# A change to a kernel

A Trainium2 kernel in raw Bass. Each change is traced through the code before it is run; then its result is given, and at the end why.

## The inputs

From the reference program:

~~~python
kernel_name = 'mk_gnn_resnorm_d4_gnn_r64_590b6a'
~~~

The reference program's inputs, by name, type and shape:

~~~text
x: float32 [50000, 256]
src: int32 [25000]
dst: int32 [25000]
edge_type_16: int32 [25000]
edge_type_24: int32 [25000]
edge_weight: float32 [25000]
L0_gnn_W: float32 [256, 512]
L0_gnn_gamma: float32 [256]
L0_gnn_beta: float32 [256]
L1_gnn_W1: float32 [16, 64, 4, 4]
L1_gnn_root1: float32 [256, 256]
L1_gnn_bias1: float32 [256]
L1_gnn_W2: float32 [16, 64, 4, 4]
L1_gnn_root2: float32 [256, 256]
L1_gnn_bias2: float32 [256]
L2_gnn_relation_emb: float32 [24, 256]
L2_gnn_fc_w: float32 [256, 512]
L2_gnn_fc_b: float32 [256]
L3_gnn_W1: float32 [256, 256]
L3_gnn_b1: float32 [256]
L3_gnn_W2: float32 [256, 256]
L3_gnn_b2: float32 [256]
~~~

## The kernel

This version passes the check below. Parts that the changes do not touch are left out, as marked.

~~~python
from contextlib import ExitStack
import math
import numpy as np
import concourse.bass as bass
from concourse import mybir
F32 = mybir.dt.float32
BF16 = mybir.dt.bfloat16
F16 = mybir.dt.float16
I32 = mybir.dt.int32
ALU = mybir.AluOpType
ACT = mybir.ActivationFunctionType
AX = mybir.AxisListType
P = 128
N_NODES, D, N_EDGES = 50000, 256, 25000
TILES = -(-N_NODES // P)
ROWS = TILES * P
RING = 8
HOP, OCT = 16, 8
ALL_ROWS = ROWS + HOP * P
PAIRS = RING // 2
EP, EC = P, 196
NO_NODE = TILES * P
MAIN = TILES + 1
# ... lines 24 to 27 left out
ROW = D + 2 * R2
GROUP = 32
CHUNK_RING = 8
CHUNK_SLOTS = 24
CHUNKS = -(-(N_EDGES // P + R1 + 1) // CHUNK_SLOTS) * CHUNK_SLOTS
MESSAGES = CHUNKS * P
EPS = 1e-5
FAR = 1 << 20
DST_BATCHES, DST_IN_TABLES = 26, 18
DST_BEFORE = DST_BATCHES + DST_IN_TABLES
SCATTERS_LATER = EC - DST_BEFORE
EMPTY = 1 << 16
RECORD_ROW = 1024
HOPS_FIXED = -(-TILES // HOP) - 1
# ... lines 42 to 47 stand in the diff
OTHER, NODE, KIND, WEIGHT, MESSAGE = range(5)
FIELDS = 5
LOAD, STORE, LAST = range(3)
class Graph:
    def __init__(self, sb, name, shares):
        self.meta = sb(f"{name}_meta", [P, ITEMS, FIELDS], F32)
        self.keep = sb(f"{name}_keep", [P, ITEMS], F32)
        if shares:
            self.first = sb(f"{name}_first", [P, ITEMS], F32)
            self.share = sb(f"{name}_share", [P, ITEMS], F32)
        self.table = sb(f"{name}_table", [1, 3, ITEMS], I32)
        self.groups = sb(f"{name}_groups", [1, 1], I32)
    def prepare(self, sb, name):
        self.buckets = {k: sb(f"{name}_{k}", [P, TILES + 1], I32 if k.startswith("int") else F32)
                        for k in ("count", "end", "base", "seed", "int", "int2")}
class Relations:
    def __init__(self, sb):
        self.index = sb("rel_index", [P, CHUNKS], I32)
        self.kind = sb("rel_kind", [1, CHUNKS], I32)
class Edges:
    def __init__(self, sb):
        self.records = sb("dst_records", [EP, EC, FIELDS], F32)
        self.places = sb("places", [EP, 2, EC], I32)
class Phase:
    def __init__(self, nc, name):
        self.nc, self.name, self.sems, self.ctx = nc, name, [], ExitStack()
# ... lines 74 to 82 left out
    def sb(self, name, shape, dt):
        return self.ctx.enter_context(self.nc.sbuf_tensor(f"{self.name}_{name}", shape, dt))
    def ps(self, name, shape, dt=F32):
        return self.ctx.enter_context(self.nc.psum_tensor(f"{self.name}_ps_{name}", shape, dt))
# ... lines 87 to 95 left out
class Landing:
    def __init__(self, sb, name, size=CHUNK_SLOTS * D):
        self.rows = sb(f"landing_{name}", [P, size], F32)
# ... lines 99 to 102 left out
def load_groups(eng, graph):
    return eng.value_load(graph.groups[0:1, 0:1], min_val=-(-TILES // RING), max_val=-(-MAX_ITEMS // RING))
def move_tiles(sp, graph, s, tiles, source, result, target, later=(), lead=0):
# ... lines 106 to 111 left out
    def load(stream, row, slot, used=None):
        buffer, origin, loaded, done, _ = stream
# ... lines 114 to 120 left out
    for slot in range(RING):
        sp.sem_inc(s["stored"][slot], 16)
    groups = load_groups(sp, graph)
    for stream in streams:
        for ahead in range(0, stream[4], RING):
# ... lines 126 to 142 left out
    for slot in range(RING):
# ... lines 144 to 148 left out
def gather_rows(pool, graph, s, index, gathered, source, extra=0, field=OTHER, count=N_NODES, between=None, wide=False, clear=False):
# ... lines 150 to 152 left out
        for slot in range(RING):
# ... lines 154 to 160 left out
        both = slice(slot, slot + 2)
# ... lines 162 to 167 left out
    groups = load_hops(pool, graph) * 2 if wide else load_groups(pool, graph)
    for pair in range(fixed * PAIRS):
        if pair >= PAIRS:
            pool.wait_ge(s[s["g_last"]], pair * 2 + 2 - RING)
        for item in (2 * pair, 2 * pair + 1):
# ... lines 173 to 189 left out
def ring_sems(ph, x_done, g_done="g_done", residual=False):
    s = {k: ph.sem(k) for k in ("zeroed", "out_ready", "passed", "index_copied")}
    s["in_x"] = [ph.sem(f"in_x{k}") for k in range(RING)]
    s["in_g"] = [ph.pool_dma_sem(f"in_g{k}") for k in range(PAIRS)]
    s["stored"] = [ph.sem(f"stored{k}") for k in range(RING)]
    if residual:
        s["in_res"] = [ph.sem(f"in_res{k}") for k in range(RING)]
        s["res_done"] = ph.sem("res_done")
    s["name"], s["x_done"], s["g_last"], s["ready_from"] = ph.name, x_done, g_done, 0
    return s
class Chain:
    def __init__(self, eng, sem):
        self.eng, self.sem, self.count = eng, sem, 0
    def step(self, instruction):
        self.count += 1
        instruction.then_inc(self.sem, 1)
        self.eng.wait_ge(self.sem, self.count)
class Scatter:
    LISTS = 20
    def __init__(self, pool, sems, target, place, source):
        self.pool, self.sems, self.target, self.place, self.source, self.sent = pool, sems, target, place, source, 0
# ... lines 211 to 214 left out
        self.pool.indirect_dma_start(self.target, bass.IndirectOffsetOnAxis(ap=self.place[:, column:column + 1], axis=0),
                                     self.source(column), None).then_inc(self.sems[part % 2], 16)
# ... lines 217 to 222 left out
class Constants:
    def __init__(self, sb):
        self.iota16 = sb("iota16", [P, TILES + 1], F16)
        self.iota = sb("iota", [P, TILES + 1], F32)
        self.item_id = sb("item_id", [P, ITEM_CHUNKS], F32)
        self.spare_i = sb("spare_i", [P, ITEM_CHUNKS], I32)
        self.spare = sb("spare", [P, ITEM_CHUNKS], F32)
        self.ones_row = sb("ones_row", [P, TILES + 1], F32)
        self.zero_row = sb("zero_row", [P, TILES + 1], BF16)
        self.ones = sb("ones", [P, P], F32)
        self.ones_b = sb("ones_b", [P, P], BF16)
        self.zeros_b = sb("zeros_b", [P, P], BF16)
        self.ident = sb("ident", [P, P], F32)
        self.ident_b = sb("ident_b", [P, P], BF16)
        self.before = sb("before", [P, P], BF16)
        self.not_before = sb("not_before", [P, P], BF16)
def make_constants(nc, c):
    with Phase(nc, "const") as ph:
        made, numbered, spared = ph.sem("made"), ph.sem("numbered"), ph.sem("spared")
# ... lines 242 to 269 left out
class Tables:
    KEEP = 3
    def __init__(self, ph, junk):
        self.ints = ph.sb("ints", [P, 2, 3, ITEM_CHUNKS], I32)
        self.vals = ph.sb("vals", [P, 2, 4, ITEM_CHUNKS], F32)
        self.tile_id = ph.sb("tile_id", [P, 2, ITEM_CHUNKS], F32)
        self.base, self.end, self.tmp, self.tmp2, self.main, self.tile = (
            ph.sb(k, [P, ITEM_CHUNKS], F32) for k in ("base", "end", "tmp", "tmp2", "main", "tile"))
        self.junk = junk
        self.gi = ph.sb("gi", [P, 2], I32)
    def make(self, dve, c, graphs, chain):
# ... lines 281 to 324 left out
    def turn(self, nc, sp, graphs, item_rows, s_rows, s_table):
# ... lines 326 to 341 left out
def sort_edges(nc, c, arrays, graphs, relations, edges, item_records, item_rows, w, parts, a):
# ... lines 343 to 345 left out
    RELATIONS = R1 + 1
    assert EC % BATCH == 0
    with Phase(nc, "sort") as ph:
# ... lines 349 to 351 left out
        spread = ph.sb("in_relation", [P, RELATIONS * EC], F32)
# ... lines 353 to 391 left out
        s_hot, s_hist, s_start = ph.sem("hot"), ph.sem("hist"), ph.sem("start")
# ... lines 393 to 402 left out
        with nc.Block() as block:
# ... lines 404 to 561 left out
            def _(act):
# ... lines 563 to 570 left out
                def clip(column):
# ... lines 572 to 577 left out
                    act.activation(chunk_hot[:, column % BATCH, :], chunk_far[:, k, :], ACT.Relu,
                                   scale=minus_named[:, column:column + 1], bias=named[:, column:column + 1]).then_inc(s_near, 1)
# ... lines 580 to 586 left out
            def _(pool):
                pads = graphs[0].meta
                pool.memset(pads[:, :, NODE:WEIGHT], -1.0)
                pool.memset(pads[:, :, WEIGHT], 0.0).then_inc(s_empty, 1)
# ... lines 591 to 602 left out
                        records.send(batch * BATCH + q)
                    if batch < DST_BATCHES:
                        by_dst.send(by_dst.sent)
                records.finish()
                by_dst.finish()
                assert by_dst.sent == DST_BEFORE
def pass_wait(eng, s, sem, value):
    eng.wait_ge(sem, value)
    eng.sem_inc(s["passed"], 1)
def one_hot(dve, c, graph, out, item, weight, sem):
# ... lines 613 to 624 stand in the diff
        eng.wait_ge(sem, self.number + 1)
    def wait_items(self, eng, sem):
        eng.wait_ge(sem, self.item + 2)
class WidePair(Pair):
    def __init__(self, group, n):
        super().__init__(group * 2, n)
        self.wide = 2 * n % HOP
        self.wide_lap = group + n // RING
    def each_wide(self):
        return [(self.item + q, self.slot + q, self.wide + q) for q in range(2)]
def keep_busy(pe, c, spare, n):
    for _ in range(n):
        pe.matmul(spare, c.ones_b[:], c.zero_row[:], start=True, stop=True)
def run_pairs(eng, graph, steps):
    groups = load_groups(eng, graph)
    for n in range(-max(ahead for _, ahead in steps), 0):
        for step, ahead in steps:
            if n + ahead >= 0:
                step(Pair(0, n + ahead))
    with eng.Fori(0, groups) as g:
# ... lines 645 to 650 stand in the diff
        for step, ahead in steps:
            if n + ahead >= 0:
                step(WidePair(0, n + ahead))
    with eng.Fori(0, hops) as g:
        for n in range(RING):
            for step, ahead in steps:
                step(WidePair(g, n + ahead))
class Norm:
    def __init__(self, ph, name, eps, slots=RING):
        self.sum, self.minus_mean, self.squares, self.sd, self.scale, self.bias = (
            ph.sb(f"{name}_{k}", [P, slots], F32) for k in ("sum", "minus_mean", "squares", "sd", "scale", "bias"))
        self.junk_slots = 2 if slots == RING else 4
        self.junk = ph.sb(f"{name}_junk", [P, self.junk_slots, D], F32)
        self.centred, self.squared, self.rooted, self.scaled, self.shifted = (
            ph.sem(f"{name}_{k}") for k in ("centred", "squared", "rooted", "scaled", "shifted"))
        self.eps = eps
    def centre(self, dve, pair):
        dve.tensor_scalar(self.minus_mean[:, pair.both], self.sum[:, pair.both], -1.0 / D, None, ALU.mult)\
            .then_inc(self.centred, 1)
    def square(self, act, pair, values):
        pair.wait(act, self.centred)
        for q, (j, k) in enumerate(pair.each()):
            if self.junk_slots == 4 and q >= 4:
                act.wait_ge(self.squared, j - 3)
            act.activation(self.junk[:, k % self.junk_slots, :], values[:, k, :], ACT.Square, bias=self.minus_mean[:, k:k + 1],
                           accum_out=self.squares[:, k:k + 1]).then_inc(self.squared, 1)
    def spread(self, act, pair, values):
        self.square(act, pair, values)
        pair.wait_items(act, self.squared)
        act.activation(self.sd[:, pair.both], self.squares[:, pair.both], ACT.Sqrt, scale=1.0 / D, bias=self.eps[:])\
            .then_inc(self.rooted, 1)
    def invert(self, dve, pair):
        pair.wait(dve, self.rooted)
        dve.reciprocal(self.scale[:, pair.both], self.sd[:, pair.both]).then_inc(self.scaled, 1)
    def shift(self, dve, pair):
        pair.wait(dve, self.scaled)
        dve.tensor_tensor(self.bias[:, pair.both], self.minus_mean[:, pair.both], self.scale[:, pair.both], ALU.mult)\
            .then_inc(self.shifted, 1)
    def apply(self, act, s, pair, result, values, scale=None, done=None):
        pass_wait(act, s, self.shifted, pair.number + 1)
        for _, k in pair.each():
            act.wait_ge(s["stored"][k], (pair.lap + 1) * 16)
            act.activation(result[:, k, 0:D], values[:, k, :], ACT.Identity,
# ... lines 694 to 700 stand in the diff
        spare = unused[:].rearrange("p i f -> p (i f)")
        scaled, shifted = (spare[:, n * RING * D:(n + 1) * RING * D].rearrange("p (k d) -> p k d", d=D) for n in range(2))
        both = ph.sb("both", [P, HOP, 2 * D], F32)
        x, x_t = both[:, :, 0:D], both[:, :, D:2 * D]
        index = ph.sb("index", [P, RING, 1], I32)
        hot = ph.sb("hot", [P, RING, P], F32)
        ps_a = [ph.ps(f"a{k}", [P, 2 * D])[:, 0:D] for k in range(2)]
        ps_b = [ph.ps(f"b{k}", [P, 2 * D])[:, 0:D] for k in range(4)]
        s = ring_sems(ph, "summed", "a_done")
        for k in ("made", "a_done", "acc", "b_done", "products", "scaled", "shifted", "summed", "cleared", "rest_cleared"):
# ... lines 711 to 714 left out
        with nc.Block() as block:
            @block.sync
            def _(sp):
# ... lines 718 to 721 left out
                def load(row, slot):
                    sp.dma_start(both[:, slot, :], x_both[bass.ds(row, P), :]).then_inc(in_both[slot], 16)
# ... lines 724 to 727 left out
                for slot in range(RING):
                    sp.sem_inc(s["stored"][slot], 16)
                hops = load_hops(sp, graph)
                with sp.Fori(0, hops) as g:
                    for half in range(2):
# ... lines 733 to 735 left out
                        for k in range(RING):
                            sp.wait_ge(s["summed"], first + (k + 1))
                            load(next_rows[k], half * RING + k)
                            sp.wait_ge(s["out_ready"], first + (k + 1))
                            sp.dma_start(x_out[bass.ds(rows[k], P), :], result[:, k, :]).then_inc(s["stored"][k], 16)
                for slot in range(RING):
                    sp.wait_ge(s["stored"][slot], (hops * 2 + 1) * 16)
                    sp.sem_inc(s["passed"], 1)
                for slot in range(HOP):
                    sp.wait_ge(in_both[slot], (hops + 1) * 16)
                    sp.sem_inc(s["passed"], 1)
            @block.gpsimd
# ... lines 748 to 754 stand in the diff
                assert by_dst.sent == SCATTERS_LATER
            @block.vector
            def _(dve):
                def make(pair):
                    for j, k in pair.each():
                        one_hot(dve, c, graph, hot[:, k, :], j, graph.meta[:, bass.ds(j, 1), WEIGHT], s["made"])
                def accumulate(pair):
                    for j, k in pair.each():
                        pass_wait(dve, s, s["a_done"], j + 1)
                        dve.wait_ge(s["acc"], j + 1)
                        dve.scalar_tensor_tensor(agg_t[:, k, :], agg_t[:, (k - 1) % RING, :],
                                                 graph.keep[:, bass.ds(j, 1)], ps_a[k % 2], ALU.mult, ALU.add)\
                            .then_inc(s["acc"], 1)
                        one_hot(dve, c, graph, hot[:, (k + 2) % RING, :], j + 2, graph.meta[:, bass.ds(j + 2, 1), WEIGHT],
                                s["made"])
                def centre_inner(pair):
                    pair.wait_items(dve, s["products"])
                    inner.centre(dve, pair)
                def combine(pair):
# ... lines 774 to 776 left out
                    pair.wait(dve, inner.scaled)
# ... lines 778 to 781 left out
                    for j, k, m in pair.each_wide():
                        pass_wait(dve, s, in_both[m], (pair.wide_lap + 1) * 16)
                        dve.wait_ge(s["shifted"], j + 1)
                        dve.scalar_tensor_tensor(summed[:, k, :], shifted[:, k, :], 0.0, x[:, m, :], ALU.max, ALU.add,
                                                 accum_out=outer.sum[:, k:k + 1]).then_inc(s["summed"], 1)
                def centre_outer(pair):
                    pair.wait_items(dve, s["summed"])
                    outer.centre(dve, pair)
                dve.memset(agg_t[:, RING - 1, :], 0.0).then_inc(s["zeroed"], 1)
# ... lines 791 to 794 left out
                dve.sem_inc(s["acc"], 1)
# ... lines 796 to 799 left out
            def _(act):
                def take(pair):
                    for j, k in pair.each():
                        act.wait_ge(s["b_done"], j + 1)
# ... lines 804 to 809 left out
            def _(pe):
                def gather_sum(pair):
# ... lines 812 to 818 left out
                def product(pair):
# ... lines 820 to 830 left out
def count_edges_and_message(nc, c, graphs, all_node_rows, relations, records, name, blocks, x_in, messages, landing):
# ... lines 832 to 839 left out
    graph, node_rows = graphs[1], all_node_rows[1]
    assert FAST % P == 0 and FIRST_LOOK + 2 * FAST_GROUPS <= PAIRS_ALL
    with Phase(nc, name) as ph:
        R = CHUNK_RING
        wide = ph.sb("wide", [P, 2, R1, P], F32)
        gathered, message = landing.slots(CHUNK_SLOTS), ph.sb("message", [P, R, D], F32)
        x_t = ph.sb("x_t", [P, R, D], F32)
# ... lines 847 to 849 left out
        hot = ph.sb("hot", [P, RING, P], BF16)
# ... lines 851 to 858 left out
        ps_x = [ph.ps(f"x{k}", [P, 2, D]) for k in range(2)]
# ... lines 860 to 863 left out
        s = {k: ph.sem(k) for k in ("made", "counted", "taken", "zeroed", "passed", "name_turned", "named", "named_out", "keyed",
                                    "summed", "hot_t", "kind2", "looked", "own", "shared", "chain", "last", "meta",
                                    "compared", "wide", "turned", "xt", "product", "message")}
# ... lines 867 to 870 left out
        with nc.Block() as block:
            @block.sync
            def _(sp):
# ... lines 874 to 895 left out
                groups = load_groups(sp, graph)
# ... lines 897 to 917 left out
            def _(pool):
                limit = pool.alloc_register(f"limit_{name}")
                pool.reg_mov(limit, N_NODES - 1)
                for chunk in range(CHUNKS):
                    slot = chunk % CHUNK_SLOTS
# ... lines 923 to 928 left out
            def _(dve):
# ... lines 930 to 932 left out
                def make(item, half):
                    quad = slice(half * HALF, (half + 1) * HALF)
                    dve.tensor_tensor(hot[:, quad, :], graph.meta[:, bass.ds(item, HALF), NODE].unsqueeze(2).broadcast_to([P, HALF, P]),
                                      c.iota[:, 0:P].unsqueeze(1).broadcast_to([P, HALF, P]), ALU.is_equal)
                    kinds(kind[:, quad, :], item, HALF).then_inc(s["made"], 1)
# ... lines 938 to 973 left out
                groups = load_groups(dve, graph)
                for n in ("own", "hot_t", "kind2"):
                    dve.sem_inc(s[n], FAST_GROUPS)
                dve.sem_inc(s["made"], 2 * FAST_GROUPS)
# ... lines 978 to 1008 left out
            def _(act):
# ... lines 1010 to 1016 left out
                groups = load_groups(act, graph)
# ... lines 1018 to 1027 left out
            def _(pe):
                regs = [pe.alloc_register(f"kind_{name}_{k}") for k in range(R)]
                last_regs = [pe.alloc_register(f"last{k}") for k in range(RING)]
                def turn(pair):
# ... lines 1032 to 1038 left out
                def product(pair, kinds):
# ... lines 1040 to 1078 left out
                groups = load_groups(pe, graph)
# ... lines 1080 to 1099 left out
def message_phase(nc, c, relations, name, blocks, x_in, messages, landing):
    with Phase(nc, name) as ph:
        R = CHUNK_RING
        wide = ph.sb("wide", [P, 2, R1, P], F32)
        gathered, message = landing.slots(CHUNK_SLOTS), ph.sb("message", [P, R, D], F32)
        x_t = ph.sb("x_t", [P, R, D], F32)
        ps_x = [ph.ps(f"x{k}", [P, 2, D]) for k in range(2)]
# ... lines 1107 to 1114 left out
        with nc.Block() as block:
# ... lines 1116 to 1129 left out
            def _(pool):
                limit = pool.alloc_register(f"limit_{name}")
                pool.reg_mov(limit, N_NODES - 1)
                for chunk in range(CHUNKS):
                    slot = chunk % CHUNK_SLOTS
# ... lines 1135 to 1140 left out
            def _(pe):
                regs = [pe.alloc_register(f"kind_{name}_{k}") for k in range(R)]
                def turn(lap, n):
# ... lines 1144 to 1149 left out
                def product(pair, n, kinds):
# ... lines 1151 to 1174 left out
                lap = CHUNKS // CHUNK_SLOTS - 1
# ... lines 1176 to 1182 left out
            def _(act):
                with act.Fori(0, laps) as lap:
                    for n in range(R // 2):
                        act.wait_ge(s_turned, lap * (R // 2) + (n + 1))
                        act.copy(x_t[:, 2 * n:2 * n + 2, :], ps_x[n % 2][:]).then_inc(s_xt, 1)
            @block.vector
            def _(dve):
# ... lines 1190 to 1192 left out
                with dve.Fori(1, laps) as lap:
                    for n in range(R // 2):
                        dve.wait_ge(s_stored[n], lap * 16)
                        dve.sem_inc(s_passed, 1)
                        dve.wait_ge(s_product, lap * (R // 2) + (n + 1))
                        dve.tensor_copy(message[:, 2 * n:2 * n + 2, :], ps_m[n % 2][:]).then_inc(s_message, 1)
def relation_layer(nc, c, graph, name, root, bias, eps, x_in, messages, x_out, landing, residual=None, project=None):
    with Phase(nc, name) as ph:
        gathered = landing.slots(RING)
        x, x_t, total, biased = (
            ph.sb(k, [P, RING, D], F32) for k in ("x", "x_t", "total", "biased"))
        result = ph.sb("result", [P, RING, D if project is None else ROW], F32)
        res, summed = (None, None) if residual is None else (ph.sb(k, [P, RING, D], F32) for k in ("res", "summed"))
        index = ph.sb("index", [P, RING, 1], I32)
        hot = ph.sb("hot", [P, RING, P], F32)
        if project is not None:
            heads = project
            y_t = ph.sb("y_t", [P, 4, D], F32)
            ps_y = [ph.ps(f"y{k}", [P, 2, D]) for k in range(2)]
            ps_p = [ph.ps(f"p{k}", [P, 2 * D])[:, 0:4 * R2].rearrange("p (k r) -> p k r", k=2) for k in range(2)]
        r = 0 if project is None else 2
        ps_x = [ph.ps(f"x{k}", [P, 2, D]) for k in range(2)]
        ps_b = [ph.ps(f"b{k}", [P, 2, D]) for k in range(2)]
        s = ring_sems(ph, "turned", "b_done", residual is not None)
        for k in ("made_hot", "turned", "xt", "b_done", "total", "biased", "summed", "applied", "y_turned", "yt", "projected"):
            s[k] = ph.sem(k)
        if project is not None:
            s["ready_from"] = 4
        norm = Norm(ph, "norm", eps) if residual is not None else None
        both_bias = bias[:].unsqueeze(1).broadcast_to([P, 2, D])
        with nc.Block() as block:
# ... lines 1224 to 1230 stand in the diff
            @block.vector
            def _(dve):
                def make_hot(pair):
                    for j, k in pair.each():
                        one_hot(dve, c, graph, hot[:, k, :], j, graph.share[:, bass.ds(j, 1)], s["made_hot"])
                def add_up(pair, q):
                    j, k = pair.each()[q]
                    if q == 0:
                        pass_wait(dve, s, s["b_done"], pair.item + 2)
                    dve.wait_ge(s["total"], j + 1)
                    dve.scalar_tensor_tensor(total[:, k, :], total[:, (k - 1) % RING, :],
                                             graph.keep[:, bass.ds(j, 1)], ps_b[k // 2 % 2][:, k % 2, :],
                                             ALU.mult, ALU.add).then_inc(s["total"], 1)
                def add_bias(pair):
                    if residual is None:
                        dve.wait_ge(s["total"], pair.item + 3)
                        dve.tensor_tensor(biased[:, pair.both, :], total[:, pair.both, :], both_bias, ALU.add)\
                            .then_inc(s["biased"], 1)
                    else:
                        for j, k in pair.each():
                            pass_wait(dve, s, s["in_res"][k], (pair.lap + 1) * 16)
                        dve.tensor_tensor(biased[:, pair.both, :], res[:, pair.both, :], both_bias, ALU.add)\
                            .then_inc(s["res_done"], 2)
                def add_residual(pair):
                    pass_wait(dve, s, s["res_done"], pair.item + 2)
                    for j, k in pair.each():
                        dve.wait_ge(s["total"], j + 2)
                        dve.scalar_tensor_tensor(summed[:, k, :], total[:, k, :], 1.0, biased[:, k, :], ALU.mult, ALU.add,
                                                 accum_out=norm.sum[:, k:k + 1]).then_inc(s["summed"], 1)
                def centre(pair):
                    pair.wait_items(dve, s["summed"])
                    norm.centre(dve, pair)
                def finish(pair):
                    pair.wait(dve, s["projected"])
                    dve.tensor_copy(result[:, pair.both, D:], ps_p[pair.slot // 2 % 2]).then_inc(s["out_ready"], 2)
# ... lines 1266 to 1270 left out
                if residual is None:
                    steps = [(lambda p: add_up(p, 0), 1), (make_hot, 3), (lambda p: add_up(p, 1), 1), (add_bias, 0)]
                else:
                    steps = [(lambda p: add_up(p, 0), r + 1), (add_bias, r + 2), (lambda p: add_up(p, 1), r + 1), (make_hot, r + 3),
# ... lines 1275 to 1278 left out
            def _(act):
                def evacuate(pair):
                    pair.wait_items(act, s["turned"])
                    for j, k in pair.each():
                        act.activation(x_t[:, k, :], ps_x[k // 2 % 2][:, k % 2, :], ACT.Copy,
                                       scale=graph.first[:, bass.ds(j, 1)]).then_inc(s["xt"], 1)
                def relu(pair):
                    pass_wait(act, s, s["biased"], pair.number + 1)
# ... lines 1287 to 1289 left out
                def evacuate_y(pair):
                    pair.wait(act, s["y_turned"])
                    q = slice(pair.slot % 4, pair.slot % 4 + 2)
                    act.copy(y_t[:, q, :], ps_y[pair.slot // 2 % 2][:]).then_inc(s["yt"], 1)
                if residual is None:
                    run_pairs(act, graph, ((evacuate, 4), (relu, 0)))
                else:
# ... lines 1297 to 1299 left out
                    steps = [(lambda p: norm.spread(act, p, summed), r), (evacuate, r + 4)]
# ... lines 1301 to 1303 left out
            def _(pe):
                def turn(pair):
                    if not isinstance(pair.number, int) or pair.number > 1:
                        pe.wait_ge(s["xt"], pair.item - 2)
                    for j, k in pair.each():
                        pe.wait_ge(s["in_x"][k], (pair.lap + 1) * 16)
# ... lines 1310 to 1312 left out
                        last.then_inc(s["turned"], 1)
                def products(pair):
# ... lines 1315 to 1317 left out
                    for j, k in pair.each():
                        sums = ps_b[k // 2 % 2][:, k % 2, :]
                        pe.wait_ge(s["xt"], j + 1)
                        for f in range(2):
                            pe.matmul(sums, x_t[:, k, f * P:(f + 1) * P], root[:, f, :], start=(f == 0), stop=False)
                        pe.wait_ge(s["in_g"][k // 2], (pair.lap + 1) * 32)
                        pe.matmul(sums, hot[:, k, :], gathered[:, k, :], start=False, stop=True).then_inc(s["b_done"], 1)
                def turn_y(pair):
                    pe.wait_ge(s["yt"], pair.number + 1)
                    pair.wait_items(pe, s["applied"])
                    for j, k in pair.each():
                        for f in range(2):
                            last = pe.transpose(ps_y[k // 2 % 2][:, k % 2, f * P:(f + 1) * P],
                                                result[:, k, f * P:(f + 1) * P], c.ident[:])
                    last.then_inc(s["y_turned"], 1)
                def project_y(pair):
                    pe.wait_ge(s["out_ready"], pair.item + 2)
                    pe.wait_ge(s["yt"], pair.number + 3)
# ... lines 1336 to 1339 left out
                    last.then_inc(s["projected"], 1)
                run_pairs(pe, graph, ((products, r + 2), (turn, r + 4)) + (((turn_y, 1), (project_y, 0)) if project else ()))
def interaction_layer(nc, c, graph, w1, w2, bias, eps, x_in, x_out, landing):
    with Phase(nc, "l3") as ph:
        gathered = landing.slots(RING)
        x, agg_t, x_t, mix_t, biased, leaky, summed, result = (
            ph.sb(k, [P, RING, D], F32) for k in ("x", "agg_t", "x_t", "mix_t", "biased", "leaky", "summed",
                                                  "result"))
        index = ph.sb("index", [P, RING, 1], I32)
        hot = ph.sb("hot", [P, RING, P], F32)
# ... lines 1350 to 1359 stand in the diff
        norm = Norm(ph, "norm", eps)
# ... lines 1361 to 1367 stand in the diff
            @block.vector
            def _(dve):
                def make(pair):
# ... lines 1371 to 1398 stand in the diff
                        .then_inc(s["guarded"], 1)
                def invert(pair):
                    pair.wait(dve, s["guarded"])
                    dve.reciprocal(inverse[:, pair.both], guarded[:, pair.both]).then_inc(s["inverted"], 1)
# ... lines 1403 to 1463 stand in the diff
LN_SCALE = 16
class InverseRoot:
    def __init__(self, ph, name):
        self.v, self.log, self.y, self.a, self.b, self.root = (
            ph.sb(f"{name}_{k}", [P, HOP], F32) for k in ("v", "log", "y", "a", "b", "root"))
        self.have_v, self.logged, self.first, self.s_a, self.s_b, self.done = (
            ph.sem(f"{name}_{k}") for k in ("have_v", "logged", "first", "s_a", "s_b", "done"))
    def guess(self, act, shift, pair):
        pair.wait(act, self.have_v)
        act.activation(self.log[:, pair.both], self.v[:, pair.both], ACT.Ln, scale=float(2 ** LN_SCALE)).then_inc(self.logged, 1)
        pair.wait(act, self.logged)
        act.activation(self.y[:, pair.both], self.log[:, pair.both], ACT.Exp, scale=-0.5, bias=shift[:])\
            .then_inc(self.first, 1)
    def square(self, dve, pair):
        pair.wait(dve, self.first)
        dve.tensor_tensor(self.a[:, pair.both], self.y[:, pair.both], self.y[:, pair.both], ALU.mult).then_inc(self.s_a, 1)
    def weigh(self, dve, pair):
        pair.wait(dve, self.s_a)
        dve.scalar_tensor_tensor(self.b[:, pair.both], self.a[:, pair.both], -0.5, self.v[:, pair.both], ALU.mult, ALU.mult)\
            .then_inc(self.s_b, 1)
    def improve(self, dve, pair):
        pair.wait(dve, self.s_b)
# ... lines 1486 to 1488 left out
class Octet:
    def __init__(self, group, n, general=None):
        self.number = group * 2 + n
        self.item = group * HOP + OCT * n
        self.base = OCT * (n % 2)
        self.half = n % 2
        self.lap = group + n // 2
        self.both = slice(self.base, self.base + OCT)
        self.dynamic = not isinstance(self.number, int)
        self.landing = self.half
        self.landings = self.lap + (1 - HOPS_FIXED + OCTETS_FIXED // LANDINGS)
        self.general = general if self.dynamic else self.number >= OCTETS_FIXED
        assert self.general is not None
        if not self.general and not self.dynamic:
            self.landing, self.landings = self.number % LANDINGS, self.number // LANDINGS + 1
        self.landed_at = slice(self.landing * OCT, (self.landing + 1) * OCT)
# ... lines 1505 to 1508 left out
    def each(self):
        return [(self.item + q, self.base + q) for q in range(OCT)]
    def after(self, n):
        return self.dynamic or self.number >= n
    def wait(self, eng, sem):
        eng.wait_ge(sem, self.number + 1)
    def wait_items(self, eng, sem):
        eng.wait_ge(sem, self.item + OCT)
# ... lines 1517 to 1521 left out
        for step, ahead in steps:
# ... lines 1523 to 1525 left out
        for step, ahead in steps:
# ... lines 1527 to 1533 left out
def attention_hop(nc, c, graph, name, node_rows, w, x_in, x_out, landing, residual=None):
    last_hop = residual is not None
    width = D if last_hop else ROW
    with Phase(nc, name) as ph:
        x = ph.sb("x", [P, HOP, width], F32)
        head = ph.sb("head", [P, HOP, R2], F32)
        gathered = landing.slots(LANDINGS * OCT, ROW)
# ... lines 1541 to 1545 left out
        chance, hot = ph.sb("chance", [P, OCT, P], F32), ph.sb("hot", [P, OCT, P], F32)
        z = ph.sb("z", [P, HOP, width], F32)
        result = ph.sb("result", [P, HOP, width], F32)
        both, own = ph.sb("both", [P, OCT, R2], F32), ph.sb("own", [P, OCT, R2], F32)
# ... lines 1550 to 1555 left out
        res = ph.sb("res", [P, OCT, D], F32) if last_hop else None
        ps_e = ph.ps("e", [P, OCT, P])
        ps_s = ph.ps("s", [P, 2 * D])
        ps_a = ps_s[:, 0:OCT * R2].rearrange("p (k r) -> p k r", r=R2)
# ... lines 1560 to 1567 left out
        def sums(q):
# ... lines 1569 to 1590 left out
        in_x, in_head, in_res = ([[ph.sem(f"{n}_{kind}{k}") for k in range(2)] for kind in ("fixed", "later")]
# ... lines 1592 to 1594 left out
        if last_hop:
            norm, inv2 = Norm(ph, "norm", None, HOP), InverseRoot(ph, "inv2")
        with nc.Block() as block:
# ... lines 1598 to 1736 left out
            def _(dve):
# ... lines 1738 to 1758 left out
                    dve.tensor_tensor(both[:], ps_a, gathered[:, o.landed_at, D:D + R2], ALU.add).then_inc(s["both"], 1)
# ... lines 1760 to 1767 left out
                def guard(o):
# ... lines 1769 to 1835 left out
                def centre(o):
# ... lines 1837 to 1862 left out
                if last_hop:
                    steps = [(add_residual, 0), (find_kinds, 3), (centre, 0), (scores, 2), (guard, 1), (part(add_self, 0), 1),
# ... lines 1865 to 1875 left out
                def measure(o, first, n):
                    for j, k in o.each()[first:first + n]:
                        if o.general:
                            act.wait_ge(s["added"], j + 2)
                        else:
                            act.wait_ge(s["mixed"], j + 1)
                        act.activation(squares[:, k % OCT, :], z[:, k, 0:D], ACT.Square, accum_out=total_sq[:, k:k + 1])\
                            .then_inc(s["squared"], 1)
# ... lines 1884 to 1908 left out
                def apply(o):
                    pass_wait(act, s, norm.shifted, o.number + 1)
                    for j, k in o.each()[SCALED_BY_DVE:]:
                        act.activation(result[:, k, :], result[:, k, :], ACT.Identity, scale=inv2.root[:, k:k + 1],
                                       bias=norm.bias[:, k:k + 1]).then_inc(s["out_ready"], 1)
# ... lines 1914 to 1942 left out
                def spread(o, h):
                    if h == 0:
                        o.wait(pe, s["score"])
                        o.wait(pe, s["masked"])
                    first = o.base + h * 4
                    if o.after(1):
                        pe.wait_ge(s["made"], o.number * 2 + (h - 1))
                    pe.matmul(ps_e[:, h * 4:h * 4 + 4, :], c.ident_b[:], mask[:, first:first + 4, :], start=True, stop=False)
                    for q in range(4):
                        last = pe.matmul(ps_e[:, h * 4 + q, :], score[:, first + q:first + q + 1].broadcast_to([P, P]),
                                         c.ident[:], start=False, stop=(q == 3))
                    if h == 1:
                        last.then_inc(s["e_done"], 1)
# ... lines 1956 to 1983 left out
    def __init__(self, sb):
        self.heads = sb("heads_w", [P, 2, 2 * R2], F32)
        self.heads_bias = sb("heads_bias", [P, OCT, R2], F32)
        self.l3 = [sb(f"l3_w{k}", [P, 2, D], F32) for k in range(2)]
        self.l3_bias = sb("l3_bias", [P, D], F32)
        self.eps = sb("eps", [P, 1], F32)
        self.shift = sb("shift", [P, 1], F32)
# ... lines 1991 to 1994 left out
        self.bias = [sb(f"l1_bias{k}", [P, D], F32) for k in range(2)]
class WeightParts:
    def __init__(self, sb):
        self.fc = sb("fc", [P, 2, 2 * D + 1], F32)
        self.rel = sb("rel", [P, 2, R2], F32)
        self.bias2 = sb("bias2", [P, D], F32)
# ... lines 2001 to 2051 left out
def build(nc, a, out):
    def dram(name, shape, dt=F32):
        return nc.dram_tensor(name, shape, dt).ap()
    with ExitStack() as ctx:
        def sb(name, shape, dt):
            return ctx.enter_context(nc.sbuf_tensor(name, shape, dt))
# ... lines 2058 to 2066 left out
        with ExitStack() as first:
            def sb_first(name, shape, dt):
                return first.enter_context(nc.sbuf_tensor(name, shape, dt))
# ... lines 2070 to 2122 left out
~~~

## The check

Each version is built for the chip and then run in the instruction-level simulator with its race detector on. The run must end, and the outputs must be finite and agree with the reference within bounds. A version can fail by a data race, a semaphore race, a deadlock, NaN or inf, wrong values, a read of memory that it has not written, or a refusal by the build. The simulator fills memory that was never written with NaN and refuses most reads of bytes that still belong to an earlier tile.

## Change 1, to the kernel above

~~~diff
--- before.py
+++ after.py
@@ -42,6 +42,7 @@
 OCTETS_FIXED = HOPS_FIXED * 2
 LATER = -(-MAX_ITEMS // RING) * RING + 3 * RING - OCTETS_FIXED * OCT
 LANDINGS = 3
+PAIRS_FIXED = OCTETS_FIXED * OCT // 2
 assert OCTETS_FIXED % LANDINGS == 0
 assert EMPTY > NO_NODE and MAIN % OCT == 0 and EP * EC - N_EDGES <= P
 assert EP * EC >= N_EDGES and max(R1, R2) < GROUP and ITEMS <= RECORD_ROW
@@ -613,12 +614,14 @@
     dve.tensor_scalar(out, c.iota[:, 0:P], graph.meta[:, bass.ds(item, 1), NODE],
                       weight, ALU.is_equal, ALU.mult).then_inc(sem, 1)
 class Pair:
-    def __init__(self, group, n):
+    def __init__(self, group, n, general=None):
         self.number = group * PAIRS + n
         self.item = group * RING + 2 * n
         self.slot = 2 * n % RING
         self.lap = group + n // PAIRS
         self.both = slice(self.slot, self.slot + 2)
+        self.bank = self.slot // 2 % 2
+        self.general = general if general is not None else isinstance(self.number, int) and self.number >= PAIRS_FIXED
     def each(self):
         return [(self.item + q, self.slot + q) for q in range(2)]
     def wait(self, eng, sem):
@@ -645,6 +648,25 @@
         for n in range(PAIRS):
             for step, ahead in steps:
                 step(Pair(g, n + ahead))
+def run_split_pairs(eng, graph, steps):
+    most = max(ahead for _, ahead in steps)
+    looped = (PAIRS_FIXED - most) // PAIRS
+    groups = load_groups(eng, graph)
+    for n in range(-most, 0):
+        for step, ahead in steps:
+            if n + ahead >= 0:
+                step(Pair(0, n + ahead))
+    with eng.Fori(0, looped) as g:
+        for n in range(PAIRS):
+            for step, ahead in steps:
+                step(Pair(g, n + ahead, general=False))
+    for n in range(looped * PAIRS, PAIRS_FIXED):
+        for step, ahead in steps:
+            step(Pair(0, n + ahead))
+    with eng.Fori(PAIRS_FIXED // PAIRS, groups) as g:
+        for n in range(PAIRS):
+            for step, ahead in steps:
+                step(Pair(g, n + ahead, general=True))
 def run_wide_pairs(eng, graph, steps):
     hops = load_hops(eng, graph)
     for n in range(-max(ahead for _, ahead in steps), 0):
@@ -694,7 +716,7 @@
                            scale=(self.scale if scale is None else scale)[:, k:k + 1], bias=self.bias[:, k:k + 1])\
                 .then_inc(s["out_ready"] if done is None else done, 1)
 def mean_layer(nc, c, graph, w, gamma, beta, eps, x_in, x_both, x_out, edges, records, landing, unused):
-    PAIRS_FIXED = TILES // RING * PAIRS
+    PAIRS_UNROLLED = TILES // RING * PAIRS
     with Phase(nc, "l0") as ph:
         gathered = landing.slots(RING)
         agg_t, products, summed, result = (ph.sb(k, [P, RING, D], F32) for k in ("agg_t", "products", "summed", "result"))
@@ -748,7 +770,7 @@
             def _(pool):
                 by_dst = Scatter(pool, s_records, records[:], edges.places[:, 1, :], lambda column: edges.records[:, column, :])
                 def between(pair):
-                    for n in range(pair * SCATTERS_LATER // PAIRS_FIXED, (pair + 1) * SCATTERS_LATER // PAIRS_FIXED):
+                    for n in range(pair * SCATTERS_LATER // PAIRS_UNROLLED, (pair + 1) * SCATTERS_LATER // PAIRS_UNROLLED):
                         by_dst.send(DST_BEFORE + n)
                 gather_rows(pool, graph, s, index, gathered, x_in, extra=2, between=between, wide=True, clear=True)
                 by_dst.finish()
@@ -1224,7 +1246,7 @@
             @block.sync
             def _(sp):
                 later = () if residual is None else ((res, residual, s["in_res"], s["res_done"], 4 + 2 * r),)
-                move_tiles(sp, graph, s, x, x_in, result, x_out, later, lead=4 + 2 * r)
+                move_tiles(sp, graph, s, x, x_in, result, x_out, later, lead=4 + 2 * r if later else 6)
             @block.gpsimd
             def _(pool):
                 gather_rows(pool, graph, s, index, gathered, messages, field=MESSAGE, count=MESSAGES)
@@ -1350,10 +1372,10 @@
         squares = ph.sb("squares", [P, 2, D], F32)
         square_sum, length, guarded, inverse = (ph.sb(k, [P, RING], F32) for k in ("square_sum", "length", "guarded",
                                                                                    "inverse"))
-        ps_a = [ph.ps(f"a{k}", [P, 2 * D])[:, 0:D] for k in range(2)]
-        ps_x = [ph.ps(f"x{k}", [P, 2 * D])[:, 0:D] for k in range(2)]
-        ps_b = [ph.ps(f"b{k}", [P, 2 * D])[:, 0:D] for k in range(4)]
-        s = ring_sems(ph, "summed", "a_done")
+        res = ph.sb("res", [P, RING, D], F32)
+        ps_a, ps_x, ps_b = ([ph.ps(f"{n}{k}", [P, 2, D]) for k in range(2)] for n in "axb")
+        both_bias = bias[:].unsqueeze(1).broadcast_to([P, 2, D])
+        s = ring_sems(ph, "turned", "a_done", residual=True)
         for k in ("made", "turned", "a_done", "acc", "xt", "mix", "b_done", "biased", "leaky", "squared", "rooted",
                   "guarded", "inverted", "summed"):
             s[k] = ph.sem(k)
@@ -1361,7 +1383,7 @@
         with nc.Block() as block:
             @block.sync
             def _(sp):
-                move_tiles(sp, graph, s, x, x_in, result, x_out, lead=2)
+                move_tiles(sp, graph, s, x, x_in, result, x_out, ((res, x_in, s["in_res"], s["summed"], 2),), lead=8)
             @block.gpsimd
             def _(pool):
                 gather_rows(pool, graph, s, index, gathered, x_in, extra=2)
@@ -1371,28 +1393,30 @@
                     for j, k in pair.each():
                         one_hot(dve, c, graph, hot[:, k, :], j, graph.meta[:, bass.ds(j, 1), WEIGHT], s["made"])
                 def accumulate(pair):
+                    if not pair.general:
+                        return
                     for j, k in pair.each():
                         pass_wait(dve, s, s["a_done"], j + 1)
                         dve.wait_ge(s["acc"], j + 1)
                         dve.scalar_tensor_tensor(agg_t[:, k, :], agg_t[:, (k - 1) % RING, :],
-                                                 graph.keep[:, bass.ds(j, 1)], ps_a[k % 2], ALU.mult, ALU.add)\
+                                                 graph.keep[:, bass.ds(j, 1)], ps_a[pair.bank][:, k % 2, :], ALU.mult, ALU.add)\
                             .then_inc(s["acc"], 1)
-                        one_hot(dve, c, graph, hot[:, (k + 2) % RING, :], j + 2, graph.meta[:, bass.ds(j + 2, 1), WEIGHT],
-                                s["made"])
                 def mix(pair):
-                    pair.wait_items(dve, s["xt"])
-                    for j, k in pair.each():
-                        dve.wait_ge(s["acc"], j + 2)
-                        dve.scalar_tensor_tensor(mix_t[:, k, :], x_t[:, k, :], 1.0, agg_t[:, k, :], ALU.add, ALU.mult)\
-                            .then_inc(s["mix"], 1)
+                    pass_wait(dve, s, s["xt"], pair.number + 1)
+                    if pair.general:
+                        dve.wait_ge(s["acc"], pair.item + 3)
+                        sums = agg_t[:, pair.both, :]
+                    else:
+                        pair.wait_items(dve, s["a_done"])
+                        sums = ps_a[pair.bank][:]
+                    dve.scalar_tensor_tensor(mix_t[:, pair.both, :], x_t[:, pair.both, :], 1.0, sums, ALU.add, ALU.mult)\
+                        .then_inc(s["mix"], 1)
                 def activate(pair):
-                    for j, k in pair.each():
-                        dve.wait_ge(s["b_done"], j + 1)
-                        dve.tensor_tensor(biased[:, k, :], ps_b[k % 4], bias[:], ALU.add).then_inc(s["biased"], 1)
-                    for j, k in pair.each():
-                        dve.wait_ge(s["biased"], j + 1)
-                        dve.scalar_tensor_tensor(leaky[:, k, :], biased[:, k, :], 0.2, biased[:, k, :], ALU.mult, ALU.max)\
-                            .then_inc(s["leaky"], 1)
+                    pair.wait_items(dve, s["b_done"])
+                    dve.tensor_tensor(biased[:, pair.both, :], ps_b[pair.bank][:], both_bias, ALU.add).then_inc(s["biased"], 1)
+                    pair.wait(dve, s["biased"])
+                    dve.scalar_tensor_tensor(leaky[:, pair.both, :], biased[:, pair.both, :], 0.2, biased[:, pair.both, :],
+                                             ALU.mult, ALU.max).then_inc(s["leaky"], 1)
                 def guard(pair):
                     pair.wait(dve, s["rooted"])
                     dve.tensor_scalar(guarded[:, pair.both], length[:, pair.both], 1e-12, None, ALU.max)\
@@ -1403,61 +1427,67 @@
                 def add(pair):
                     pair.wait(dve, s["inverted"])
                     for j, k in pair.each():
-                        dve.scalar_tensor_tensor(summed[:, k, :], leaky[:, k, :], inverse[:, k:k + 1], x[:, k, :],
+                        pass_wait(dve, s, s["in_res"][k], (pair.lap + 1) * 16)
+                        dve.scalar_tensor_tensor(summed[:, k, :], leaky[:, k, :], inverse[:, k:k + 1], res[:, k, :],
                                                  ALU.mult, ALU.add, accum_out=norm.sum[:, k:k + 1]).then_inc(s["summed"], 1)
                 def centre(pair):
                     pair.wait_items(dve, s["summed"])
                     norm.centre(dve, pair)
                 dve.memset(agg_t[:, RING - 1, :], 0.0).then_inc(s["zeroed"], 1)
-                make(Pair(0, 0))
                 dve.wait_ge(s["zeroed"], 1)
-                dve.sem_inc(s["acc"], 1)
-                run_pairs(dve, graph, ((guard, 1), (mix, 3), (invert, 1), (activate, 2), (add, 1),
-                                       (lambda p: norm.invert(dve, p), 0), (lambda p: norm.shift(dve, p), 0),
-                                       (accumulate, 5), (centre, 1)))
+                dve.sem_inc(s["acc"], 2 * PAIRS_FIXED + 1)
+                run_split_pairs(dve, graph, ((guard, 1), (mix, 4), (invert, 1), (activate, 2), (add, 1),
+                                             (lambda p: norm.invert(dve, p), 0), (lambda p: norm.shift(dve, p), 0),
+                                             (make, 6), (accumulate, 5), (centre, 1)))
             @block.scalar
             def _(act):
                 def evacuate(pair):
+                    pair.wait_items(act, s["turned"])
+                    act.copy(x_t[:, pair.both, :], ps_x[pair.bank][:]).then_inc(s["xt"], 1)
+                def measure(pair):
+                    pair.wait(act, s["leaky"])
                     for j, k in pair.each():
-                        act.wait_ge(s["turned"], j + 1)
-                        act.copy(x_t[:, k, :], ps_x[k % 2]).then_inc(s["xt"], 1)
-                def measure(pair):
-                    for j, k in pair.each():
-                        act.wait_ge(s["leaky"], j + 1)
                         act.activation(squares[:, k % 2, :], leaky[:, k, :], ACT.Square, accum_out=square_sum[:, k:k + 1])\
                             .then_inc(s["squared"], 1)
                     pair.wait_items(act, s["squared"])
                     act.activation(length[:, pair.both], square_sum[:, pair.both], ACT.Sqrt).then_inc(s["rooted"], 1)
-                run_pairs(act, graph, ((lambda p: norm.spread(act, p, summed), 0), (measure, 2), (evacuate, 4),
-                                       (lambda p: norm.apply(act, s, p, result, summed), 0)))
+                run_split_pairs(act, graph, ((lambda p: norm.spread(act, p, summed), 0), (measure, 2), (evacuate, 5),
+                                             (lambda p: norm.apply(act, s, p, result, summed), 0)))
             @block.tensor
             def _(pe):
+                def later(pair, n):
+                    return not isinstance(pair.number, int) or pair.number >= n
                 def gather_sum(pair):
+                    if later(pair, 2):
+                        pe.wait_ge(s["mix"], pair.number - 1)
                     for j, k in pair.each():
                         pe.wait_ge(s["in_g"][k // 2], (pair.lap + 1) * 32)
                         pe.wait_ge(s["made"], j + 1)
                         for f in range(2):
-                            last = pe.matmul(ps_a[k % 2][:, f * P:(f + 1) * P], gathered[:, k, f * P:(f + 1) * P],
+                            last = pe.matmul(ps_a[pair.bank][:, k % 2, f * P:(f + 1) * P], gathered[:, k, f * P:(f + 1) * P],
                                              hot[:, k, :], start=True, stop=True)
                         last.then_inc(s["a_done"], 1)
                 def turn(pair):
+                    if later(pair, 2):
+                        pe.wait_ge(s["xt"], pair.number - 1)
                     for j, k in pair.each():
                         pe.wait_ge(s["in_x"][k], (pair.lap + 1) * 16)
                         for f in range(2):
-                            last = pe.transpose(ps_x[k % 2][:, f * P:(f + 1) * P], x[:, k, f * P:(f + 1) * P], c.ident[:])
+                            last = pe.transpose(ps_x[pair.bank][:, k % 2, f * P:(f + 1) * P], x[:, k, f * P:(f + 1) * P], c.ident[:])
                         last.then_inc(s["turned"], 1)
                 def product(pair):
-                    pair.wait_items(pe, s["xt"])
+                    if later(pair, 2):
+                        pe.wait_ge(s["biased"], pair.number - 1)
+                    pair.wait(pe, s["xt"])
+                    pair.wait(pe, s["mix"])
                     for j, k in pair.each():
+                        sums = ps_b[pair.bank][:, k % 2, :]
                         for i in range(2):
-                            pe.matmul(ps_b[k % 4], x_t[:, k, i * P:(i + 1) * P], w1[:, i, :], start=(i == 0), stop=False)
-                    for j, k in pair.each():
-                        pe.wait_ge(s["mix"], j + 1)
+                            pe.matmul(sums, x_t[:, k, i * P:(i + 1) * P], w1[:, i, :], start=(i == 0), stop=False)
                         for i in range(2):
-                            last = pe.matmul(ps_b[k % 4], mix_t[:, k, i * P:(i + 1) * P], w2[:, i, :], start=False,
-                                             stop=(i == 1))
+                            last = pe.matmul(sums, mix_t[:, k, i * P:(i + 1) * P], w2[:, i, :], start=False, stop=(i == 1))
                         last.then_inc(s["b_done"], 1)
-                run_pairs(pe, graph, ((product, 3), (turn, 4), (gather_sum, 5)))
+                run_split_pairs(pe, graph, ((product, 3), (turn, 5), (gather_sum, 5)))
 MASK = -1e30
 FLOOR = -1e29
 TINY = 1e-24
~~~

### Trace

1. The hunks in order.
- Constants: `PAIRS_FIXED = OCTETS_FIXED * OCT // 2`, now global.
- `Pair`: new `general`, `bank = slot // 2 % 2`.
- `run_split_pairs`: a prologue, a loop over fixed pairs, an unrolled stretch, a loop over general pairs.
- `mean_layer`: local constant renamed `PAIRS_UNROLLED`, in `between` too.
- `relation_layer`: `lead` is 6 instead of 4 when there is no residual.
- `interaction_layer` buffers: `res` added, 8 x 256 x 4 = 8 KiB per partition; `ps_a`, `ps_x`, `ps_b` become two tiles each of `[P, 2, D]`; `ring_sems` now keys x on `turned` and makes `in_res`.
- `move_tiles`: a later stream for `res`, lead 8 for x.
- DVE: `accumulate` skips fixed pairs, `mix` and `activate` work by pair, `make` is its own step, `add` reads `res`, `acc` is seeded with `2 * PAIRS_FIXED + 1`.
- ACT and PE: pairwise evacuation, new waits on `mix`, `xt`, `biased`.

2. Do the pair numbers join up? `TILES` = 391, `HOPS_FIXED` = 24, `OCTETS_FIXED` = 48, `PAIRS_FIXED` = 192. On DVE `most` = 6, so `looped` = 186 // 4 = 46; the last looped step is 183 and reaches pair 189, still fixed. The unrolled stretch runs n = 184..191, reaching pair 197, with `general` decided by `number >= 192`. The last loop starts at g = 48, n = 192, make reaching 198. On PE and ACT `most` = 5, and 187 // 4 is again 46. No pair is skipped or doubled. `load_groups` has a minimum of 49, so the general loop runs at least once.

3. `acc`: the seed is 385. Item 384, the first of pair 192, waits for `j + 1` = 385 and passes on the seed; item 385 waits for 386. `mix` waits for `pair.item + 3` = 387, after both. Item 384 reads `agg_t` slot 7, zeroed by the memset, which DVE awaits through `zeroed`. The initial read is defined.

4. `mean_layer` and `lead=6`: the rename covers both uses printed. For the relation layer without residual, PE turns four pairs, eight items, ahead, so a wait for `turned` six items further ahead is within reach. The body of `move_tiles` is left out; the printed `range(0, stream[4], RING)` makes one prologue pass for 6 as for 4. Nothing printed blocks it.

5. x and `res` in the interaction layer. The readers of x are now only PE's transposes; `add` takes `res[:, k, :]` after `pass_wait(dve, s, s["in_res"][k], (pair.lap + 1) * 16)`. With lead 8, SP at item i needs item i+8 turned; PE is ten items ahead. With lead 2, `summed` needs item i+2, and `add` runs one pair ahead. Taking i = 2p: turn(p+4) is in PE iteration p-1, behind product(p+2), which needs mix(p+2) and biased(p), both from DVE iteration p-2. Those need stores only of items well before 2p. No circle appears. At the end turn reaches item 8G+9 and the last SP wait is 8G+8, so it is met.

6. SBUF reuse. `make(n+6)` overwrites the `hot` slots of pair n+2; DVE has already waited in `mix(n+4)` for `a_done` of pair n+4, or through `acc` in the general form. `mix(n+4)` overwrites `mix_t` of pair n, whose product was awaited by `activate(n)`. `evacuate(n+5)` overwrites `x_t` of pair n+1; ACT's `measure(n+2)` waited on `leaky`, hence on `b_done` of n+2, hence on product(n+1) and mix(n+1). `activate(n+2)` overwrites `leaky` of pair n-2, whose measure lies behind the `rooted` wait in `guard(n+1)`. All of these are ordered.

7. PSUM size and legality: `[P, 2, D]` fp32 is 2 x 256 x 4 = 2 KiB, exactly one bank, so six banks are used. Each matmul writes 128 or 256 columns inside one bank. `mix` has one PSUM input, `sums`, beside SBUF `x_t`; `activate` has `ps_b` beside SBUF bias. For `ps_b`, item 0 finishes its four matmuls before item 1's `start=True` clears bits, so no open group is hurt.

8. PSUM reuse between pairs. `gather_sum` of pair n+2 waits for `mix >= n+1`, that is, mix of pair n, after all DVE reads of that bank. `turn` waits on `xt`, `product` on `biased`, the same way. These close.

9. PSUM within a pair. Both items of a pair now share a bank: `ps_a[pair.bank][:, k % 2, :]`. Readers must therefore wait for both, or PE must wait for the read before it writes the second item. `evacuate` uses `pair.wait_items(act, s["turned"])`; `activate` uses `pair.wait_items(dve, s["b_done"])`; fixed `mix` uses `pair.wait_items(dve, s["a_done"])`. Does general `accumulate` do so? It kept `pass_wait(dve, s, s["a_done"], j + 1)` for each item.

Trace pair 192: slot 0, bank 0, items 384 and 385. PE writes `ps_a[0][:, 0, :]`; its last matmul takes `a_done` to 385. PE goes straight on to item 385 and writes `ps_a[0][:, 1, :]`. Meanwhile DVE passes `a_done >= 385`, then `acc >= 385`, and reads `ps_a[0][:, 0, :]`. The columns differ; bank and partitions are the same.

10. Does anything else order that read after PE's second item? PE's own waits for item 385 are `in_g[0]`, already met for the pair, and `made >= 386`, supplied by `make(192)` one DVE iteration earlier. On DVE before `accumulate(n+5)` the waits are `a_done` or `acc` for pair n+4, `b_done` for n+2, and norm semaphores for n or n+1. In PE order gather_sum(n+5) follows product(n+3), so none of them covers it. Nor does PE wait for the DVE read: its `mix >= number - 1` concerns the pair two back. The pair is unordered. The Trainium skill's PSUM page says two engines touching the same bank and quadrant collide even at disjoint columns, and asks for guarding by bank. Before the change items used separate tiles `ps_a[k % 2]`, each padded to a bank, so `j + 1` was enough there.

11. Remaining places: `res` adds 8 KiB and eight or nine semaphores; the totals cannot be formed from the printed lines. `ps_x` and `ps_b` stay closed by step 9.

12. Weighing: scheduling, counts and SBUF reuse hold. The fault met is the general `accumulate`, which reads the first half of a bank while PE may be writing the second; with at least 49 groups it is reached in every run, from pair 192 on. Whether it is flagged depends on the detector judging by order and by bank; where timing alone decided, PE may already have finished. A shortage of space is the lesser doubt. The forecast is a PSUM bank race.

Verdict before the run: it fails with a data race (chance of passing: 24 in 100).

### Result

The version failed with a data race.

~~~text
PsumBankConflict: PSUM bank conflict (core 0): DVE READ(l3_ps_a0) and the earlier PE WRITE(l3_ps_a0) both use PSUM bank 0, partitions 0-31, and nothing orders them: the earlier instruction is PE instruction #18518 and engine DVE is only synchronized with PE instructions through #18516.
Prior Instruction I-50450 :  PE Matmult out=[dt.float32@l3_ps_a0_set+384:[[512, 128], [1, 128]]] in=[dt.float32@l3_hot_set+128:[[1024, 128], [1, 128]], dt.float32@landing_last_set+384:[[7296, 128], [1, 128]]] start_tensor_calc=True stop_tensor_calc=True tile_size=(128, 128) tile_position=(0, 0)  update:S[l3_a_done]++1
Current Instruction I-49165 : DVE TensorScalarPtr wait:S[l3_acc]>=385 out=[dt.float32@l3_agg_t_set:[[2048, 128], [1, 256]]] in=[dt.float32@l3_agg_t_set+1792:[[2048, 128], [1, 256]], dt.float32@by_dst_keep_set+384:[[896, 128], [1, 1]], dt.float32@l3_ps_a0_set:[[512, 128], [1, 256]]] op0=AluOpType.mult reverse0=False op1=AluOpType.add reverse1=False apply_transpose=False is_tensor_scalar_addr=False is_scalar_tensor_tensor=True is_tensor_tensor_scan=False negate_second_output=False  update:S[l3_acc]++1
~~~

## Trying a fix

Steps 9 and 10 found it. The DVE read waiting on `l3_acc` >= 385 is item 384 on `ps_a0`. PE #18518 writes column 384, item 385's second half; DVE is synchronized only through #18516, item 384's last matmul. The repair must await both items' `a_done`.

~~~diff
--- before.py
+++ after.py
@@ -1396,6 +1396,6 @@
                     if not pair.general:
                         return
+                    pass_wait(dve, s, s["a_done"], pair.item + 2)
                     for j, k in pair.each():
-                        pass_wait(dve, s, s["a_done"], j + 1)
                         dve.wait_ge(s["acc"], j + 1)
                         dve.scalar_tensor_tensor(agg_t[:, k, :], agg_t[:, (k - 1) % RING, :],
~~~

For pair 192 the wait becomes `a_done` >= 386, after every PE write to that bank; the next use waits for this pair's `mix`. PE reaches item 385 without needing this accumulate: `make(n+6)` ran one DVE iteration earlier, and the needed `mix` precedes too. No circle appears, and no space is added. The remaining risk is a fault in the later general pairs or the closing waits of `move_tiles`, which the first run did not reach. Chance of passing: 77 in 100.

The patched version passed the check.

The run confirms that the pair-level wait removes the bank race, and it meets no fault in the later general pairs or the closing waits; the patched version was not run on a chip. The patch cures the fault. It gives up the overlap of item 384's read with PE's writes for item 385, which sharing a bank rules out. `mix`, `activate` and `evacuate` already wait for both items.

## Why change 1 failed

The rule that decides the case is the Trainium skill's PSUM page: guard by bank and quadrant, not by address. Before the change `ps_a[k % 2]` gave neighbouring items separate banks, and `one_hot` for `j + 2`, issued after the read, held back the next write to that bank. By that page an overlap on a chip raises `PSUM_COLLISION` and the read mostly returns wrong data; whether these two would overlap in time was not run.

The trace in hindsight. The forecast of the trace was right, by the real cause. Step 9 decided it: it asked of each reader of a shared bank whether it waits for both items. Step 10 then ruled out other ordering. Its list of DVE waits omits `xt` for pair n+4 and `in_res`; the `xt` wait covers PE only up to `turn(n+4)`, before the write in question. What `in_res` covers rests on the left-out body of `move_tiles`; the message settles it, since DVE was synchronized with PE only through #18516.

Step 11 left a count open that the printed lines settle, "eight or nine semaphores": `ring_sems` with `residual=True` adds eight `in_res` and one `res_done`, nine.

Steps 4 and 5 rested partly on the left-out body of `move_tiles`. The patched version passes, which settles the doubt about space and, in the simulator, those about the new `lead` values and a deadlock. The trace named no second fault beyond the doubt about space.

To carry over. When two PSUM outputs that had a bank each are packed into one bank, check that every read is ordered, by a wait on either side, against each matmul that writes the same bank and quadrant, not only against the one that wrote the columns being read.
